# A change to a kernel

A Trainium2 kernel in Tile for eight cores. Each change is traced through the code before it is run; then its result is given, and at the end why.

## The inputs

From the reference program:

~~~python
kernel_name = 'mk_conv_preact_d2_conv_nchw512_d53f94'
~~~

The reference program's inputs, by name, type and shape, before any split over the cores:

~~~text
x: bfloat16 [2, 512, 64, 64]
L0_conv_ln_w: bfloat16 [512]
L0_conv_ln_b: bfloat16 [512]
L0_conv_in_proj_w: bfloat16 [2048, 512]
L0_conv_conv_w: bfloat16 [1024, 4]
L0_conv_conv_b: bfloat16 [1024]
L0_conv_x_proj_w: bfloat16 [64, 1024]
L0_conv_dt_proj_w: bfloat16 [1024, 32]
L0_conv_dt_proj_b: bfloat16 [1024]
L0_conv_A_log: bfloat16 [1024, 16]
L0_conv_D_skip: bfloat16 [1024]
L0_conv_out_proj_w: bfloat16 [512, 1024]
L1_conv_w_qkv: bfloat16 [1536, 512]
L1_conv_w_out: bfloat16 [512, 512]
L1_conv_b_out: bfloat16 [512]
~~~

## The kernel

This version passes the check below. Parts that the changes do not touch are left out, as marked.

~~~python
import concourse.bass as bass
import concourse.tile as tile
from contextlib import ExitStack
from concourse import mybir
from concourse.libnrt import PhysicalAddress, get_dma_mask_from_physical, logical_to_physical_core_id
from concourse.kernels.custom_comms.mesh import (
    tile_mesh_allgather_device,
    tile_mesh_alltoall_device,
)
BF = mybir.dt.bfloat16
F32 = mybir.dt.float32
H16 = mybir.dt.float16
# ... lines 13 to 20 left out
T = 512
NCH = L // T
N = 16
NP = N // 2
CH = [(0, 2), (2, 2), (4, 2), (6, 2)]
def input_shard_spec():
    return {}
def kernel(tc, ins, outs):
    nc = tc.nc
    PE, V, S, G, SP = nc.tensor, nc.vector, nc.scalar, nc.gpsimd, nc.sync
    with tc.manual_schedule(engines={mybir.EngineType.Activation}):
        body(tc, nc, PE, V, S, G, SP, ins, outs)
def body(tc, nc, PE, V, S, G, SP, ins, outs):
# ... lines 34 to 37 left out
    d0 = (pid % 4) * 256
    pidv = nc.vector.partition_id()
    b4 = (pidv // 4) * 4
    def P0(n):
        return ins["L0_conv_" + n]
    def P1(n):
        return ins["L1_conv_" + n]
    with ExitStack() as top:
        cst = top.enter_context(tc.sbuf_pool(name="cst", bufs=1))
        misc = top.enter_context(tc.psum_pool(name="misc", bufs=2))
        dram = top.enter_context(tc.tile_pool(name="dram", bufs=2, space=bass.MemoryType.DRAM))
        alt = {"pool": None, "i": 0}
        def mps(shape, dt=F32):
            if alt["pool"] is not None:
                alt["i"] += 1
                if alt["i"] % 2:
                    return alt["pool"].tile(shape, dt, tag=alt["tag"], name="m")
            return misc.tile(shape, dt, tag="m", name="m")
        def ctile(shape, dt, name):
            return cst.tile(shape, dt, name=name)
        def rsqrt_eps(dst, src, tmp, eps):
            V.tensor_scalar(tmp, src, 0.0, eps, ALU.max, ALU.add)
            G.tensor_tensor(dst, tmp, mhalf[:, 0:dst.shape[-1]], ALU.pow)
        def lnexp():
            S.preload_act_table_set("natural_log_exp_and_others")
        lnexp()
        late = {}
        bo = ctile([128, 4], F32, "bo")
        eps5 = 1e-5
        mhalf = ctile([128, 8], F32, "mhalf")
        ident = ctile([128, 128], BF, "ident")
        identh = ctile([128, 128], H16, "identh")
        gm = ctile([128, 128], F32, "gm")
        lp = top.enter_context(tc.sbuf_pool(name="late", bufs=1, side="right"))
        x2 = lp.tile([128, 4, 2, T], BF, name="x2")
        pro_st = ExitStack()
        pro = pro_st.enter_context(tc.sbuf_pool(name="pro", bufs=1, side="right"))
        with ExitStack() as ph1:
            big = ph1.enter_context(tc.sbuf_pool(name="big", bufs=1))
            ck = ph1.enter_context(tc.sbuf_pool(name="ck", bufs=2))
            wk = ph1.enter_context(tc.sbuf_pool(name="wk", bufs=3))
            scs = ExitStack()
            sc = scs.enter_context(tc.sbuf_pool(name="sc", bufs=1))
            psb = scs.enter_context(tc.psum_pool(name="psb", bufs=2))
            psy = scs.enter_context(tc.psum_pool(name="psy", bufs=1))
            ddr = ph1.enter_context(tc.tile_pool(name="ddr", bufs=1, space=bass.MemoryType.DRAM))
            alt["pool"] = psb
            alt["tag"] = "bp"
            def bt(shape, dt, name):
                return big.tile(shape, dt, name=name)
            xst = [ck.tile([128, 4, T], BF, name="xst", tag="xq", bufs=3) for _ in range(2)]
            xsv = x[bass.ds(bidx, 1), :, bass.ds((pid % 4) * 16, 16), :].rearrange("b (g p) h w -> p (b g) (h w)", p=128)
            for i in range(2):
                for hf in range(2):
                    SP.dma_start(out=xst[i][:, 2 * hf:2 * hf + 2, :], in_=xsv[:, 2 * hf:2 * hf + 2, i * T:(i + 1) * T])
            xv = x[bass.ds(bidx, 1), :, :, :].rearrange("b (g p) h w -> p (b g) (h w)", p=128)
            state = {p: {} for p in range(NCH)}
            st_c = {c: {} for c in range(len(CH))}
            def load(p, pool=None):
                if pool is None:
                    xc = ck.tile([128, 4, T], BF, name="xc", tag="xc")
                else:
                    xc = sc.tile([128, 4, T], BF, name="xcp", tag="cbc", bufs=8)
                SP.dma_start(out=xc[:], in_=xv[:, :, p * T:(p + 1) * T])
# ... lines 102 to 108 stand in the diff
            V.memset(wsel[:, bass.ds(b4, 4)], 1.0)
            V.memset(mhalf[:], -0.5)
            V.memset(ident[:], 1.0)
            G.affine_select(out=ident[:], in_=ident[:], pattern=[[-1, 128]], compare_op=ALU.is_equal,
                            fill=0.0, base=0, channel_multiplier=1)
            V.memset(gm[:], 1.0 / 16.0)
            G.affine_select(out=gm[:], in_=gm[:], pattern=[[-16, 8], [0, 16]], compare_op=ALU.is_ge,
                            fill=0.0, base=0, channel_multiplier=1)
            G.affine_select(out=gm[:], in_=gm[:], pattern=[[16, 8], [0, 16]], compare_op=ALU.is_ge,
                            fill=0.0, base=15, channel_multiplier=-1)
            o512 = pro.tile([128, 128], F32, name="o512")
            V.memset(o512[:], 1.0 / 512.0)
            onesh = bt([128, 128], H16, "onesh")
            V.memset(onesh[:], 1.0)
            hlast = bt([128, 2, N], BF, "hlast")
            V.memset(hlast[:], 0.0)
            wdt = pro.tile([128, 2, 128], BF, name="wdt")
            V.memset(wdt[:], 0.0)
            rwt = [bt([128, T], H16, f"rw{i}") for i in range(2)]
# ... lines 128 to 133 stand in the diff
            bst1 = pro.tile([128, 3, 2, 6], F32, name="bst1")
            mv1 = pro.tile([128, 3, 2], F32, name="mv1")
            junk = psb.tile([128, T], F32, name="junk", tag="bp")
            s3h = bt([128, 2, 2], F32, "s3h")
            for i in range(2):
                for cb in range(3):
                    V.bn_stats(bst1[:, cb, i, :], xst[i][:, cb, :])
                S.activation(junk[:], xst[i][:, 3, :], AF.Copy, accum_out=s3h[:, 0, i:i + 1])
                S.activation(junk[:], xst[i][:, 3, :], AF.Square, accum_out=s3h[:, 1, i:i + 1])
            for cb in range(3):
                V.bn_aggr(mv1[:, cb, :], bst1[:, cb, :, :])
            sq1 = bt([128, 3], F32, "sq1")
            V.tensor_mul(sq1[:], mv1[:, :, 0], mv1[:, :, 0])
            V.tensor_copy(stq[:, 0, 0:3], mv1[:, :, 0])
            V.tensor_add(stq[:, 1, 0:3], mv1[:, :, 1], sq1[:])
            s3 = bt([128, 2], F32, "s3")
            V.tensor_add(s3[:], s3h[:, :, 0], s3h[:, :, 1])
            V.tensor_scalar(stq[:, :, 3], s3[:], 1.0 / 1024, None, ALU.mult)
            sta1 = pro.tile([128, 8, 8], F32, name="sta1")
# ... lines 153 to 181 stand in the diff
            dgd = [ddr.tile([128 * 2049], H16, name=f"dgd{j}") for j in range(NP)]
            def zero(j):
                SP.dma_start(out=dgd[j][0:128 * 2048].rearrange("(p f) -> p f", f=2048), in_=zt[:].rearrange("p a b c -> p (a b c)"))
            for j in range(2, NP):
                zero(j)
            V.tensor_copy(identh[:], ident[:])
            selB = bt([128, N], H16, "selB")
            V.tensor_add(selB[:], ident[:, 32:48], ident[:, 96:112])
            selC = bt([128, N], H16, "selC")
            V.tensor_add(selC[:], ident[:, 48:64], ident[:, 112:128])
            def transpose_to(dst_list, src_list, eng):
                ps = mps([128, 128 * len(src_list)], BF)
                for i, s_ in enumerate(src_list):
                    PE.transpose(ps[0:s_.shape[1], i * 128:i * 128 + s_.shape[0]], s_, ident[0:s_.shape[0], 0:s_.shape[0]])
                for dst, sl in dst_list:
                    if eng == "v":
                        V.tensor_copy(dst, ps[sl])
                    else:
                        S.activation(dst, ps[sl], AF.Copy)
            warmer = {"ps": psy.tile([128, 2 * T], F32, name="y"), "mm": (ident, xst[0])}
            def warm(n):
                ps = warmer["ps"] if "ps" in warmer else misc.tile([128, T], F32, tag="m", name="m")
                lhs, rhs = warmer["mm"]
                for _ in range(n):
                    PE.matmul(ps[:, 0:T], lhs[:], rhs[:, 0, :], start=True, stop=True)
            wT = pro.tile([128, 4, 512], BF, name="wT")
            wxpT = bt([128, 2, 64], H16, "wxpT")
            wdtT = bt([128, 2, 128], H16, "wdtT")
            A = alog
            cdg = bt([128, 2, 4, 128], H16, "cdg")
            ddg = bt([128, 2, 128], H16, "ddg")
# ... lines 213 to 234 stand in the diff
                else:
                    xq = sc.tile([128, 4, T], BF, name="xqp", tag="cbc", bufs=8)
                xc = state[p]["xc"]
                if eng == "v":
                    V.tensor_mul(xq[:], xc[:], xc[:])
                elif eng == "g":
                    G.tensor_tensor(xq[:], xc[:], xc[:], ALU.mult)
                else:
                    S.activation(xq[:], xc[:], AF.Square)
# ... lines 244 to 249 stand in the diff
            V.tensor_reduce(out=st4[:], in_=st8[:].rearrange("p r f -> p f r"), axis=AX.X, op=ALU.add)
            gps = mps([128, 8])
            PE.matmul(gps[:], gm[:], st4[:], start=True, stop=True)
            warm(5)
            mE = bt([128, 8], F32, "mE")
            V.tensor_scalar(mE[:], gps[:], 0.25, None, ALU.mult)
            m2 = bt([128, 4], F32, "m2")
            V.tensor_mul(m2[:], mE[:, 0:4], mE[:, 0:4])
            var = bt([128, 4], F32, "var")
            V.tensor_sub(var[:], mE[:, 4:8], m2[:])
# ... lines 260 to 265 stand in the diff
            PE.matmul(ops[:], o512[:], oo[:], start=True, stop=True)
            scc = bt([128, 4, 3], BF, "scc")
            V.tensor_scalar(scc[:, :, 0], sg, 1.0 / 512, None, ALU.mult)
            V.scalar_tensor_tensor(scc[:, :, 1], sg, 2.0 / 512, oo[:, 0:4], ALU.mult, ALU.mult)
            V.scalar_tensor_tensor(scc[:, :, 2], sg, 1.0 / 512, sg, ALU.mult, ALU.mult)
            O12 = bt([128, 3], F32, "O12")
            V.tensor_reduce(out=O12[:], in_=ops[:].rearrange("p (a b) -> p a b", a=3), axis=AX.X, op=ALU.add)
            isb = bt([128, 1], F32, "isb")
            V.reciprocal(isb[:], O12[:, 2:3])
# ... lines 275 to 302 stand in the diff
                for tb in range(4):
                    for cb in range(4):
                        PE.matmul(ps[:, tb, 0:2], xc[:, cb, tb * 128:(tb + 1) * 128], scc[:, cb, 0:2], start=cb == 0, stop=cb == 3)
                    for cb in range(4):
                        PE.matmul(ps[:, tb, 2:3], xq[:, cb, tb * 128:(tb + 1) * 128], scc[:, cb, 2:3], start=cb == 0, stop=cb == 3)
                state[p]["lps"] = ps
            def ln_d(p):
                ps = state[p]["lps"]
                ts = wk.tile([128, 4, 4], F32, name="ts", bufs=4)
                mu, e2, nv = ts[:, 0, :], ts[:, 1, :], ts[:, 2, :]
                V.tensor_reduce(out=e2, in_=ps[:, :, 1:3], axis=AX.X, op=ALU.add)
                V.tensor_scalar(mu, ps[:, :, 0], O12[:, 0:1], None, ALU.add)
                V.scalar_tensor_tensor(nv, mu, -1.0, mu, ALU.mult, ALU.mult)
                V.scalar_tensor_tensor(nv, e2, O12[:, 1:2], nv, ALU.add, ALU.add)
                V.tensor_scalar(nv, nv, 0.0, eps5, ALU.max, ALU.add)
# ... lines 318 to 332 stand in the diff
                rp = mps([128, T])
                PE.matmul(rp[:], onesh[:], dgr[:].rearrange("p a b -> p (a b)"), start=True, stop=True)
                rwp = mps([2, T])
                for tb in range(4):
                    PE.matmul(rwp[:, tb * 128:(tb + 1) * 128], rr2[:, tb, :], identh[:], start=True, stop=True)
                def e():
                    rb = ck.tile([128, T], H16, name="rb", bufs=2)
                    S.activation(rb[:], rp[:], AF.Copy)
                    rw = rwt[p % 2]
                    S.activation(rw[0:2, :], rwp[:], AF.Copy)
                    state[p].update(rb=rb, rw=rw)
                return e
            def mkxr(p, parts=1):
                xr = ck.tile([128, 4, T], H16, name="xr", tag="xq", bufs=3)
                w_ = 4 // parts
                for i in range(0, 4, w_):
                    V.tensor_tensor(xr[:, i:i + w_, :], state[p]["xc"][:, i:i + w_, :],
                                    state[p]["rb"][:].unsqueeze(1).to_broadcast([128, w_, T]), ALU.mult)
                state[p].update(xr=xr)
            def inproj(p, o):
                s_ = state[p]
                q = mps([128, T])
                for cb in range(4):
                    PE.matmul(q[:], wTs[:, cb, o * 128:(o + 1) * 128], s_["xr"][:, cb, :], start=cb == 0, stop=False)
                PE.matmul(q[:], c12[:, o * 128:(o + 1) * 128], s_["rw"][:], start=False, stop=True)
                return q
            def cstart(c):
                s_ = st_c[c]
                s_["xs"] = ck.tile([128, 2, 2 * T], H16, name="xs", tag="xs")
                s_["zs"] = ck.tile([128, 2, 2 * T], H16, name="zs", tag="zs")
            ev = {}
            def mkxin(p):
                xi = ck.tile([128, 2, T + 3], H16, name="xin")
                if p == 0:
                    V.memset(xi[:, :, 0:3], 0.0)
                else:
                    S.activation(xi[:, :, 0:3], state[p - 1]["xin"][:, :, T:T + 3], AF.Copy)
# ... lines 370 to 379 stand in the diff
                for j in range(4):
                    PE.matmul(q[:], cdg[:, k, j, :], xi[:, k, j:j + T], start=j == 0, stop=j == 3)
                return lambda: S.activation(st_c[c]["xs"][:, k, i * T:(i + 1) * T], q[:], fn, bias=cb_[:, k:k + 1])
            def silu_x(c):
                W = CH[c][1] * T
                for k in range(2):
                    t_ = st_c[c]["xs"]
                    S.activation(t_[:, k, 0:W], t_[:, k, 0:W], AF.Silu)
            def silu_z(c):
                W = CH[c][1] * T
                for k in range(2):
                    t_ = st_c[c]["zs"]
                    S.activation(t_[:, k, 0:W], t_[:, k, 0:W], AF.Silu)
            def xproj(c, i):
                s_ = st_c[c]
                if i == 0:
                    s_["xd"] = ck.tile([64, 2 * T], H16, name="xd", tag="sm", bufs=2)
                xs = s_["xs"]
                q = mps([64, T])
                for k in range(2):
                    PE.matmul(q[:], wxpT[:, k, :], xs[:, k, i * T:(i + 1) * T], start=k == 0, stop=k == 1)
                def e():
                    S.activation(s_["xd"][:, i * T:(i + 1) * T], q[:], AF.Copy)
                    if c == 0:
                        xgather(c, i, i + 1)
                    elif i == CH[c][1] - 1:
                        xgather(c, 0, i + 1)
                return e
            def xgather(c, i0, i1):
                s_ = st_c[c]
                cs = slice(i0 * T, i1 * T)
                agd = dram.tile([8, 64, (i1 - i0) * T], H16, name=f"agd{i1 - i0}")
                tile_mesh_allgather_device(tc, agd[:], s_["xd"][:, cs], "R p c -> S R p c", replica_groups=RG, stream="xd")
                if i0 == 0:
                    s_["pd"] = ck.tile([128, 2, 2 * T], H16, name="pd", bufs=1)
                SP.dma_start(out=s_["pd"][:, :, cs],
                             in_=agd[bass.ds(bidx * 4, 4), :, :].rearrange("(j r) p c -> (r p) j c", j=2))
            def bmm(c):
                np_ = CH[c][1]
                s_ = st_c[c]
                pd = s_["pd"]
                q = mps([128, 8, N])
                for tb in range(4 * np_):
                    for j in range(2):
                        PE.matmul(q[:, tb, :], pd[:, j, tb * 128:(tb + 1) * 128], selB[:], start=j == 0, stop=j == 1)
                s_["bT"] = ck.tile([128, 8, N], H16, name="bT", bufs=1)
                return lambda: S.activation(s_["bT"][:, 0:4 * np_, :], q[:, 0:4 * np_, :], AF.Copy)
            def cmm(c, i):
                np_ = CH[c][1]
                s_ = st_c[c]
                pd = s_["pd"]
                if i == 0:
                    s_["cc"] = ck.tile([N, 2 * T], BF, name="cc", tag="sm", bufs=2)
                q = mps([N, T])
                for j in range(2):
                    PE.matmul(q[:], selC[:], pd[:, j, i * T:(i + 1) * T], start=j == 0, stop=j == 1)
                def e():
                    if c == 0:
                        V.tensor_copy(s_["cc"][:, i * T:(i + 1) * T], q[:])
                    else:
                        S.activation(s_["cc"][:, i * T:(i + 1) * T], q[:], AF.Copy)
                    if i == np_ - 1:
                        s_["cd"] = dram.tile([N, 2 * T], BF, name="cd")
                        SP.dma_start(out=s_["cd"][:, 0:np_ * T], in_=s_["cc"][:, 0:np_ * T])
                return e
            def dtmm(c, k, i, fn=AF.Identity):
                s_ = st_c[c]
                if i == 0:
                    s_.setdefault("delta", []).append(ck.tile([128, 2 * T], F32, name="delta", tag="delta", bufs=3))
                q = mps([128, T])
                for j in range(2):
                    PE.matmul(q[:], wdtT[:, k, :], s_["pd"][:, j, i * T:(i + 1) * T], start=j == 0, stop=j == 1)
                return lambda: S.activation(s_["delta"][k][:, i * T:(i + 1) * T], q[:], fn, bias=dtb[:, k:k + 1])
            def splus(c):
                W = CH[c][1] * T
                for k in range(2):
                    d_ = st_c[c]["delta"][k]
                    S.activation(d_[:, 0:W], d_[:, 0:W], AF.Softplus)
                lnexp()
            def mkdu(c, k, eng=None, i=None):
                s_ = st_c[c]
                W = CH[c][1] * T
                if i is not None:
                    if i == 0:
                        s_["du"] = [ck.tile([128, 2 * T], H16, name="du", tag="sm", bufs=2)]
                    cs = slice(i * T, (i + 1) * T)
                    V.tensor_tensor(s_["du"][k][:, cs], s_["delta"][k][:, cs], s_["xs"][:, k, cs], ALU.mult)
                    return
                du = ck.tile([128, 2 * T], H16, name="du", tag="sm", bufs=2)
                (eng or V).tensor_tensor(du[:, 0:W], s_["delta"][k][:, 0:W], s_["xs"][:, k, 0:W], ALU.mult)
                s_.setdefault("du", []).append(du)
            def mkduT(c, k, eng="s"):
                s_ = st_c[c]
                np_ = CH[c][1]
                du = s_["du"][k]
                pt = mps([128, 8, 128], H16)
                for tb in range(4 * np_):
                    PE.transpose(pt[:, tb, :], du[:, tb * 128:(tb + 1) * 128], identh[:])
                def e():
                    duT = ck.tile([128, 8, 128], H16, name="duT", bufs=3)
                    if eng == "v":
                        V.tensor_copy(duT[:, 0:4 * np_, :], pt[:, 0:4 * np_, :])
                    else:
                        S.activation(duT[:, 0:4 * np_, :], pt[:, 0:4 * np_, :], AF.Copy)
                    s_.setdefault("duT", []).append(duT)
                return e
            def bcl(c, j, direct=False):
                p0, np_ = CH[c]
                s_ = st_c[c]
                W = np_ * T
                tb = 4 * np_
                dg = sc.tile([128, 2, 8, 128], H16, name="dg", bufs=8)
                if direct:
                    for i in range(2):
                        n = 2 * j + i
                        G.affine_select(out=dg[:, i, 0:tb, :], in_=s_["bT"][:, 0:tb, n:n + 1].to_broadcast([128, tb, 128]),
                                        pattern=[[0, tb], [1, 128]], compare_op=ALU.is_equal, fill=0.0, base=0,
                                        channel_multiplier=-1)
                else:
                    dv = dgd[j][:].rearrange("(p f) -> p f", f=2049)[:, 0:2048].rearrange("p (i t f) -> p i t f", i=2, f=128)[:, :, 0:tb, 0]
                    for i in range(2):
                        SP.dma_start(out=dv[:, i, :], in_=s_["bT"][:, 0:tb, 2 * j + i])
# ... lines 502 to 510 left out
            def flush():
                c, k, n, g_ = pend.pop(0)
                np_ = CH[c][1]
# ... lines 514 to 522 left out
            def gate(c, k):
                np_ = CH[c][1]
                s_ = st_c[c]
                W = np_ * T
# ... lines 527 to 532 left out
            def main(c, hooks):
                np_ = CH[c][1]
                s_ = st_c[c]
                W = np_ * T
                for st in range(2 * N):
# ... lines 538 to 542 left out
                    dg = s_["dg"][n // 2]
# ... lines 544 to 559 left out
            def xoload(c):
                p0, np_ = CH[c]
# ... lines 562 to 568 left out
            def post(c, b, oh):
                p0, np_ = CH[c]
                ya, xo = st_c[c]["ya"], st_c[c]["xo"]
                woT = late["woT"]
                W = np_ * 64
# ... lines 574 to 583 left out
            def open_late():
# ... lines 585 to 587 left out
                lq = ph1.enter_context(tc.sbuf_pool(name="lq", bufs=1, side="right", reuse_waits="tile"))
# ... lines 589 to 603 left out
            def w2tr(j, cb):
                if cb == 0:
                    late["w2", j] = ck.tile([128, 4, 512], H16, name="w2T", tag="xq", bufs=3) if j < 3 else \
                        ck.tile([128, 4, 512], H16, name="w2T", tag="pd", bufs=1)
# ... lines 608 to 611 left out
            def early_stats():
                for i in range(8):
                    src = x2[:, i % 4, i // 4, 0:CH[-1][0] * 64]
                    S.activation(jk[:, 0:CH[-1][0] * 64], src, AF.Copy, accum_out=so[:, 0, i:i + 1])
                    S.activation(jk[:, 0:CH[-1][0] * 64], src, AF.Square, accum_out=so[:, 1, i:i + 1])
            def phase2():
                w2 = ph1.enter_context(tc.sbuf_pool(name="w2", bufs=1, reuse_waits="tile"))
# ... lines 619 to 632 left out
                c, np_, W = NC_ - 1, CH[-1][1], CH[-1][1] * 64
# ... lines 634 to 753 left out
                def ipart(b):
# ... lines 755 to 760 left out
                    for r_ in range(8):
                        PE.matmul(p[:].rearrange("p a b -> p (a b)"), ident[:], cxv[:, r_, 0:256], start=r_ == 0, stop=r_ == 7)
                    for h in range(2):
                        ps_ = slice(h * 64, h * 64 + 64)
                        V.tensor_tensor(bd[b][ps_, :, h * 64:h * 64 + 64], p[ps_, :, :],
                                        rs[ps_, :].unsqueeze(2).to_broadcast([64, 4, 64]), ALU.mult)
                def opart(b):
                    oh = w2.tile([128, 4, T], H16, name="oh", tag=f"xn{b}")
                    for o in range(4):
                        p = qps([128, T])
                        PE.matmul(p[:], bd[b][:, o, :], B[b]["qs"][:, o, :], start=True, stop=True)
                        S.activation(oh[:, o, :], p[:], AF.Copy)
                    B[b]["oh"] = oh
                def ypart(b):
                    oh = B[b]["oh"]
                    yf[b] = ck.tile([128, 4, T], BF, name="yf", tag="xs")
                    for o in range(4):
                        p = qps([128, T])
                        for cb in range(4):
                            PE.matmul(p[:], wo2T[:, cb, o * 128:(o + 1) * 128], oh[:, cb, :], start=cb == 0, stop=cb == 3)
                        V.scalar_tensor_tensor(yf[b][:, o, :], p[:], bo[:, o:o + 1], x2[:, o, b, :], ALU.add, ALU.add)
                def send(cc, b):
                    fb = fin[4 * b:4 * b + 4]
                    for arm in tc.SwitchCoreId([mybir.EngineType.Pool, mybir.EngineType.SP, mybir.EngineType.DVE]):
# ... lines 785 to 791 left out
                        else:
# ... lines 793 to 795 left out
                            for o in range(4):
                                cc.wait_inc(cc.sems[4 * b + o], inc, acquire=[fb[o][:]])
                                for hf in range(2):
                                    st = stg[(8 * b + 2 * o + hf) % len(stg)]
                                    cs = slice(hf * 256, hf * 256 + 256)
                                    V.tensor_copy(st[:, :, 0, :], yf[b][:, o, cs].rearrange("p (c f) -> p c f", f=64))
                                    V.tensor_copy(st[:, :, 1:8, :], fb[o][:, 1:8, cs].rearrange("p r (c f) -> p c r f", f=64))
                                    SP.dma_start(out=ov[:, o, b, hf * 2048:hf * 2048 + 2048], in_=st[:].rearrange("p c r f -> p (c r f)"))
# ... lines 804 to 817 left out
                opart(0)
                cpart(1)
                cgather(1)
                with tc.collective(replica_groups=RG, shared_outs=[f_[:] for f_ in fin], sems=8) as cc:
                    ypart(0)
                    ipart(1)
                    send(cc, 0)
                    qpart(1)
                    opart(1)
                    ypart(1)
                    send(cc, 1)
            ov = out[:, :, :, :].rearrange("b (g p) h w -> p g b (h w)", p=128)
# ... lines 830 to 889 stand in the diff
                bcl(0, j)
            pst.close()
            open_late()
            NC_ = len(CH)
            with tc.manual_schedule(engines={mybir.EngineType.PE, mybir.EngineType.DVE}):
                for c in range(NC_):
                    hooks, first = {}, {}
                    def at(s_, f, *a):
                        hooks.setdefault(s_, []).append(lambda: f(*a))
                    def unit(s_, f, *a, lag=1):
                        box = []
# ... lines 901 to 903 left out
                    at(3, mkdu, c, 1, G)
                    unit(6, mkduT, c, 1)
                    if d < NC_:
# ... lines 907 to 909 left out
                        for i in range(nq):
                            q = q0 + i
                            at(i, mkxr, q)
                            at(2 + 2 * i, mkxin, q)
                            for o in range(2):
                                unit(2 + 2 * i + o, xin, q, o)
                                unit(6 + 2 * i + o, conv, d, i, o)
                                unit(11 + 4 * i + o, zin, d, i, o, lag=2 - o)
                        at(12, silu_x, d)
                        at(12, lnexp)
                        for i in range(nq):
                            unit(13 + i, xproj, d, i)
                        unit(19 + w, bmm, d)
                        for i in range(nq):
                            unit(20 + w + i, cmm, d, i)
# ... lines 925 to 933 left out
                        unit(30, mkduT, d, 0)
                    if e < NC_:
                        r0, nr = CH[e]
                        for i in range(nr):
                            r_ = r0 + i
                            at(2 + i, load, r_)
                            at(14 + 4 * i, square, r_, "s")
                            at(17 + 3 * i, ln_a, r_)
                            at(18 + 3 * i, ln_d, r_)
                            at(26 + w, ln_e, r_)
                            unit(29 + i, ln_c, r_)
# ... lines 945 to 953 left out
                    if c == NC_ - 1:
                        warmer["mm"] = None
                        for j in range(4):
                            at(8 * j - 8 if j > 1 else 0, w2load, j)
                            for cb in range(4):
                                unit(3 + 7 * j + cb, w2tr, j, cb)
                        for st_ in range(28, 2 * N):
                            at(st_, lambda: warmer.update(mm=(identh, late["w2", 0])))
# ... lines 962 to 973 left out
~~~

## The check

Each version is built for the chip and then run in the instruction-level simulator with its race detector on. The run must end, and the outputs must be finite and agree with the reference within bounds. A version can fail by a data race, a semaphore race, a deadlock, NaN or inf, wrong values, a read of memory that it has not written, or a refusal by the build. The simulator fills memory that was never written with NaN and refuses most reads of bytes that still belong to an earlier tile. Tile gives a tile its slot at its first write; tiles of one tag take their slots in the order in which the code first writes them, while other ready work may be reordered; a deadlock over slots is found when the kernel is built. The race detector takes semaphore waits and drains, with what follows from them, as order. Queue order serves between TensorE's matmuls and transposes, except in the row-tile case below; on another engine it does not order a compute instruction's write after an earlier compute instruction's read, whatever the distance. It also counts as data races, when nothing orders them, two engines on one PSUM bank and 32-partition quadrant, reads included; two matmuls from different row tiles of one tiling mode into one bank and quadrant; and two Pool instructions in which different Q7 cores both read or both write the same 16 partitions, the cores being counted from each operand's start partition. A wait on an engine's compute instruction covers its earlier compute instructions. Most reads of SBUF or PSUM bytes last written under another tensor's name are refused, padding included.

## Change 1, to the kernel above

~~~diff
--- before.py
+++ after.py
@@ -102,7 +102,17 @@
                 state[p]["xc"] = xc
             pst = ExitStack()
             pst.enter_context(tc.manual_schedule(engines={mybir.EngineType.PE, mybir.EngineType.DVE, mybir.EngineType.SP}))
+            def loadb(src, shape, name):
+                t = bt(shape, BF, name + "_b")
+                SP.dma_start(out=t[:], in_=src)
+                return t, bt(shape, F32, name)
+            alog_b, alog = loadb(P0("A_log")[bass.ds(d0, 256), :].rearrange("(k p) n -> p k n", p=128), [128, 2, N], "alog")
             load(0)
+            lnw_b, lnw = loadb(P0("ln_w")[:].rearrange("(g p) -> p g", p=128), [128, 4], "lnw")
+            lnb_b = bt([128, 4], BF, "lnb_b")
+            SP.dma_start(out=lnb_b[:], in_=P0("ln_b")[:].rearrange("(g p) -> p g", p=128))
+            cw_b, cw = loadb(P0("conv_w")[bass.ds(d0, 256), :].rearrange("(k p) n -> p k n", p=128), [128, 2, 4], "cw")
+            cb_b, cb_ = loadb(P0("conv_b")[bass.ds(d0, 256)].rearrange("(k p) -> p k", p=128), [128, 2], "cbias")
             load(1)
             wsel = pro.tile([128, 8], F32, name="wsel")
             V.memset(wsel[:], 0.0)
@@ -128,6 +138,8 @@
             c12 = bt([128, 512], H16, "c12")
             for t_ in rwt + [c12]:
                 V.memset(t_[:], 0.0)
+            for t_ in rwt:
+                V.memset(t_[0:3, :], 1.0)
             zt = sc.tile([128, 2, 8, 128], H16, name="zt", tag="dg", bufs=8)
             V.memset(zt[:], 0.0)
             stq = bt([128, 2, 4], F32, "stq")
@@ -153,29 +165,19 @@
             tile_mesh_allgather_device(tc, sta1[:], stq[:].rearrange("p a b -> p (a b)"), "R p f -> S p R f", replica_groups=RG)
             hold = ddr.tile([128 * 8], F32, name="hold")
             SP.dma_start(out=hold[:].rearrange("(p f) -> p f", p=128), in_=stq[:].rearrange("p a b -> p (a b)"))
-            def loadb(src, shape, name):
-                t = bt(shape, BF, name + "_b")
-                SP.dma_start(out=t[:], in_=src)
-                return t, bt(shape, F32, name)
             wsrc = ck.tile([128, 4, 512], BF, name="wsrc", tag="xq", bufs=3)
             SP.dma_start(out=wsrc[:, 0:2, :],
                          in_=P0("in_proj_w")[bass.ds(d0, 256), :].rearrange("(k p) c -> p k c", p=128))
             SP.dma_start(out=wsrc[:, 2:4, :],
                          in_=P0("in_proj_w")[bass.ds(d0 + 1024, 256), :].rearrange("(k p) c -> p k c", p=128))
-            lnw_b, lnw = loadb(P0("ln_w")[:].rearrange("(g p) -> p g", p=128), [128, 4], "lnw")
-            lnb_b = bt([128, 4], BF, "lnb_b")
-            SP.dma_start(out=lnb_b[:], in_=P0("ln_b")[:].rearrange("(g p) -> p g", p=128))
             wxp = pro.tile([64, 256], BF, name="wxp")
             SP.dma_start(out=wxp[:], in_=P0("x_proj_w")[:, bass.ds(d0, 256)])
             for q in range(2):
                 SP.dma_start(out=wdt[:, :, q * 64:q * 64 + 32],
                              in_=P0("dt_proj_w")[bass.ds(d0, 256), :].rearrange("(k p) r -> p k r", p=128))
-            cw_b, cw = loadb(P0("conv_w")[bass.ds(d0, 256), :].rearrange("(k p) n -> p k n", p=128), [128, 2, 4], "cw")
-            cb_b, cb_ = loadb(P0("conv_b")[bass.ds(d0, 256)].rearrange("(k p) -> p k", p=128), [128, 2], "cbias")
             load(2, sc)
             load(3, sc)
             dtb_b, dtb = loadb(P0("dt_proj_b")[bass.ds(d0, 256)].rearrange("(k p) -> p k", p=128), [128, 2], "dtb")
-            alog_b, alog = loadb(P0("A_log")[bass.ds(d0, 256), :].rearrange("(k p) n -> p k n", p=128), [128, 2, N], "alog")
             dsk_b, dsk = loadb(P0("D_skip")[bass.ds(d0, 256)].rearrange("(k p) -> p k", p=128), [128, 2], "dsk")
             bob = bt([128, 4], BF, "bob")
             SP.dma_start(out=bob[:], in_=P1("b_out")[:].rearrange("(g p) -> p g", p=128))
@@ -213,22 +215,23 @@
             def wtrans(cb):
                 transpose_to([(wT[:, cb, :], (slice(None), slice(0, 512)))],
                              [wsrc[:, o, cb * 128:(cb + 1) * 128] for o in range(4)], "s")
-            def small_weights():
-                V.tensor_copy(cw[:], cw_b[:])
-                V.tensor_copy(cb_[:], cb_b[:])
+            def conv_weights():
+                G.tensor_copy(cw[:], cw_b[:])
+                G.tensor_copy(cb_[:], cb_b[:])
+                for k in range(2):
+                    for j in range(4):
+                        G.tensor_scalar(cdg[:, k, j, :], ident[:], cw[:, k, j:j + 1], None, ALU.mult)
+            def proj_weights():
                 for k in range(2):
                     transpose_to([(wxpT[:, k, :], (slice(None), slice(0, 64)))], [wxp[:, k * 128:(k + 1) * 128]], "v")
                 for k in range(2):
-                    for j in range(4):
-                        V.tensor_scalar(cdg[:, k, j, :], ident[:], cw[:, k, j:j + 1], None, ALU.mult)
+                    transpose_to([(wdtT[:, k, :], (slice(None), slice(0, 128)))], [wdt[:, k, :]], "v")
+            def small_weights():
+                G.tensor_copy(dtb[:], dtb_b[:])
+                G.tensor_copy(dsk[:], dsk_b[:])
+                G.tensor_copy(bo[:], bob[:])
                 for k in range(2):
-                    transpose_to([(wdtT[:, k, :], (slice(None), slice(0, 128)))], [wdt[:, k, :]], "v")
-                V.tensor_copy(dtb[:], dtb_b[:])
-                V.tensor_copy(alog[:], alog_b[:])
-                V.tensor_copy(dsk[:], dsk_b[:])
-                V.tensor_copy(bo[:], bob[:])
-                for k in range(2):
-                    V.tensor_scalar(ddg[:, k, :], ident[:], dsk[:, k:k + 1], None, ALU.mult)
+                    G.tensor_scalar(ddg[:, k, :], ident[:], dsk[:, k:k + 1], None, ALU.mult)
             def square(p, eng, pool=None):
                 if pool is None:
                     xq = ck.tile([128, 4, T], BF, name="xq", tag="xq", bufs=3)
@@ -244,6 +247,10 @@
                 state[p]["xq"] = xq
             warm(10)
             square(0, "v")
+            V.tensor_copy(alog[:], alog_b[:])
+            S.activation(A[:], alog[:], AF.Exp)
+            S.preload_act_table_set("silu_and_others")
+            V.tensor_copy(lnw[:], lnw_b[:])
             st8 = pro.tile([128, 8, 8], F32, name="st8")
             V.tensor_tensor(st8[:], sta1[:], wsel[:].unsqueeze(2).to_broadcast([128, 8, 8]), ALU.mult)
             st4 = bt([128, 8], F32, "st4")
@@ -260,6 +267,8 @@
             oo = bt([128, 12], F32, "oo")
             sg = oo[:, 8:12]
             rsqrt_eps(sg, var[:], var[:], eps5)
+            square(1, "v")
+            V.tensor_scalar(A[:], A[:], -1.0, None, ALU.mult)
             V.scalar_tensor_tensor(oo[:, 0:4], mE[:, 0:4], -1.0, sg, ALU.mult, ALU.mult)
             V.tensor_mul(oo[:, 4:8], oo[:, 0:4], oo[:, 0:4])
             ops = mps([128, 12])
@@ -275,28 +284,21 @@
             isb2 = bt([128, 1], F32, "isb2")
             V.tensor_mul(isb2[:], isb[:], isb[:])
             lws = bt([128, 4], F32, "lws")
-            l2 = bt([128, 4, 2], BF, "l2")
+            l2 = bt([128, 4, 3], BF, "l2")
             wTs = big.tile([128, 4, 512], H16, name="wTs", tag="wTs")
-            c3 = bt([128, 4], F32, "c3")
-            def wscale():
-                V.tensor_copy(lnw[:], lnw_b[:])
+            def wprep():
                 V.scalar_tensor_tensor(lws[:], lnw[:], isb[:], sg, ALU.mult, ALU.mult)
-                for cb in range(4):
-                    wtrans(cb)
-                    V.tensor_scalar(wTs[:, cb, :], wT[:, cb, :], lws[:, cb:cb + 1], None, ALU.mult)
                 V.tensor_scalar(l2[:, :, 0], lnw[:], -1.0, None, ALU.mult)
                 V.tensor_mul(l2[:, :, 1], lnw[:], oo[:, 0:4])
+                V.tensor_scalar(l2[:, :, 2], lnb_b[:], O12[:, 2:3], None, ALU.mult)
+            def wscale():
+                for cb in range(4):
+                    V.tensor_scalar(wTs[:, cb, :], wT[:, cb, :], lws[:, cb:cb + 1], None, ALU.mult)
             def wconst():
-                c12p = mps([2, 512])
+                c12p = mps([3, 512])
                 for cb in range(4):
                     PE.matmul(c12p[:], l2[:, cb, :], wT[:, cb, :], start=cb == 0, stop=cb == 3)
-                S.activation(c12[0:2, :], c12p[:], AF.Copy, scale=isb[0:2, :])
-                c3p = mps([128, 4])
-                for o in range(4):
-                    for cb in range(4):
-                        PE.matmul(c3p[:, o:o + 1], wT[:, cb, o * 128:(o + 1) * 128], lnb_b[:, cb:cb + 1],
-                                  start=cb == 0, stop=cb == 3)
-                S.activation(c3[:], c3p[:], AF.Copy)
+                S.activation(c12[0:3, :], c12p[:], AF.Copy, scale=isb[0:3, :])
             def ln_a(p):
                 xc, xq = state[p]["xc"], state[p]["xq"]
                 ps = mps([128, 4, 3])
@@ -318,15 +320,16 @@
                 V.tensor_scalar(nv, nv, isb2[:], None, ALU.mult)
                 G.tensor_tensor(ts[:, 3, :], nv, mhalf[:, 0:4], ALU.pow)
                 state[p]["ts"] = ts
-            def ln_e(p):
+            def ln_e(p, E=None):
+                E = E or V
                 ts = state[p]["ts"]
                 mu, r = ts[:, 0, :], ts[:, 3, :]
                 rr2 = wk.tile([128, 4, 2], H16, name="rr2", bufs=4)
-                V.tensor_mul(rr2[:, :, 0], mu, r)
-                V.tensor_copy(rr2[:, :, 1], r)
                 dgr = wk.tile([128, 4, 128], H16, name="dgr", bufs=2)
                 for tb in range(4):
-                    V.tensor_scalar(dgr[:, tb, :], identh[:], r[:, tb:tb + 1], None, ALU.mult)
+                    E.tensor_scalar(dgr[:, tb, :], identh[:], r[:, tb:tb + 1], None, ALU.mult)
+                E.tensor_tensor(rr2[:, :, 0], mu, r, ALU.mult)
+                E.tensor_copy(rr2[:, :, 1], r)
                 state[p].update(rr2=rr2, dgr=dgr)
             def ln_c(p):
                 rr2, dgr = state[p]["rr2"], state[p]["dgr"]
@@ -370,10 +373,10 @@
                 state[p]["xin"] = xi
             def xin(p, o):
                 q = inproj(p, o)
-                return lambda: S.activation(state[p]["xin"][:, o, 3:3 + T], q[:], AF.Identity, bias=c3[:, o:o + 1])
-            def zin(c, i, k, fn=AF.Identity):
+                return lambda: S.activation(state[p]["xin"][:, o, 3:3 + T], q[:], AF.Copy)
+            def zin(c, i, k, fn=AF.Copy):
                 q = inproj(CH[c][0] + i, 2 + k)
-                return lambda: S.activation(st_c[c]["zs"][:, k, i * T:(i + 1) * T], q[:], fn, bias=c3[:, 2 + k:3 + k])
+                return lambda: S.activation(st_c[c]["zs"][:, k, i * T:(i + 1) * T], q[:], fn)
             def conv(c, i, k, fn=AF.Identity):
                 xi = state[CH[c][0] + i]["xin"]
                 q = mps([128, T])
@@ -830,60 +833,64 @@
             def now(f):
                 f()
             ln_a(0)
+            ln_a(1)
             ln_d(0)
+            for cb in range(4):
+                wtrans(cb)
+            ln_d(1)
+            wprep()
             ln_e(0)
+            ln_e(1, G)
+            warm(2)
+            ec0 = ln_c(0)
             wscale()
-            now(ln_c(0))
-            square(1, "v")
+            now(ec0)
             wconst()
-            ln_a(1)
+            conv_weights()
             mkxr(0, 2)
-            ln_d(1)
-            ln_e(1)
+            now(ln_c(1))
+            mkxr(1, 2)
             mkxin(0)
             cstart(0)
-            xin0 = [xin(0, 0)]
-            now(xin0[0])
-            now(ln_c(1))
-            mkxr(1)
-            now(xin(0, 1))
-            small_weights()
-            S.activation(A[:], alog[:], AF.Exp)
-            S.preload_act_table_set("silu_and_others")
-            V.tensor_scalar(A[:], A[:], -1.0, None, ALU.mult)
+            for o in range(2):
+                now(xin(0, o))
+            proj_weights()
             mkxin(1)
             for o in range(2):
                 now(xin(1, o))
+            small_weights()
             square(2, "v", sc)
             square(3, "v", sc)
             for i in range(2):
                 for k in range(2):
                     now(conv(0, i, k, AF.Silu))
                 now(xproj(0, i))
-            for i in range(2):
-                for k in range(2):
-                    now(zin(0, i, k, AF.Silu))
-            for j in range(2):
-                zero(j)
             for p in (2, 3):
                 ln_a(p)
                 ln_d(p)
+            for p in (2, 3):
                 ln_e(p)
+            for k in range(2):
+                now(zin(0, 0, k, AF.Silu))
             for p in (2, 3):
                 now(ln_c(p))
+            for k in range(2):
+                now(zin(0, 1, k, AF.Silu))
             S.preload_act_table_set("softplus")
+            for j in range(2):
+                zero(j)
             warm(6)
+            now(cmm(0, 0))
             for k in range(2):
                 now(dtmm(0, k, 0, AF.Softplus))
             mkdu(0, 0, i=0)
             now(bmm(0))
             now(dtmm(0, 0, 1, AF.Softplus))
             mkdu(0, 0, i=1)
-            now(cmm(0, 0))
+            now(cmm(0, 1))
             now(dtmm(0, 1, 1, AF.Softplus))
             lnexp()
             now(mkduT(0, 0, "v"))
-            now(cmm(0, 1))
             bcl(0, 0, True)
             bcl(0, 1, True)
             for j in range(2, NP):
~~~

### Trace

1. The diff, in order.
- Hunk 1: `loadb` moves up; the DMAs of `alog_b`, `lnw_b`, `lnb_b`, `cw_b`, `cb_b` go beside `load(0)` on SP; tiles in `big`.
- Hunk 2: partitions 0 to 2 of both `rwt` tiles are set to 1.0.
- Hunk 3: the old places of those loads are removed; `wsrc` (tag "xq") stays.
- Hunk 4: `small_weights` splits in three, with casts and diagonals on Pool.
- Hunk 5: `alog`, Exp, the silu table and `lnw` move to just after `square(0, "v")`.
- Hunk 6: `square(1, "v")` and the negation of `A` move to just after `rsqrt_eps`.
- Hunk 7: `l2` grows to [128, 4, 3], `c12p` to [3, 512]; `c3` goes; `wprep` is split from `wscale`.
- Hunk 8: `ln_e` takes an engine.
- Hunk 9: `xin` and `zin` lose their bias.
- Hunk 10: the prologue is reordered, with a new `warm(2)`.

2. Hunk 1. Are the names ready at the first call? `d0`, `P0`, `bt`, `N` and `SP` all exist above. `cb_` and `cw` are only destination tiles here. Each `bt` name is its own tag, and the set of `big` tiles shrinks by `c3`. The matter closes at `t = bt(shape, BF, name + "_b")`.

3. Hunks 2 and 7, the bias as a third row. `c12` row 2 is isb · Σ l2[:, :, 2]·wT, with l2[:, :, 2] = lnb · O12[:, 2:3], and `V.reciprocal(isb[:], O12[:, 2:3])` gives isb = 1/O12[2]. The factors cancel, leaving Σ lnb·w, which is the old `c3`. Does anything overwrite row 2 of `rw`? `S.activation(rw[0:2, :], rwp[:], AF.Copy)` writes rows 0 and 1 only, so row 2 remains 1.0. Rows 3 to 127 are zero in both operands. The matmul shapes agree: lhsT [128, 3], output [3, 512] in one 2 KiB bank. The values hold, so dropping the bias in hunk 9 is consistent.

4. Hunk 4. Pool operands: `cw`, `cb_`, `cdg`, `ident`, `dtb`, `dsk`, `bo`, `ddg` are all SBUF, which respects the rule in the Trainium skill's PSUM page that GpSimd cannot touch PSUM. `conv_weights()` precedes the first `conv`, and `small_weights()` the first `dtmm`. Each Q7 core reads its own 16 partitions, since all operands start at partition 0. Closed.

5. Hunk 5. `A = alog`, so Exp is in place on ScalarE after the V copy; the table at that moment is the one set by `lnexp()`. After the silu preload the prologue asks ScalarE only for Copy, then Silu. The Trainium skill's ScalarE page says cheap functions such as copy are in every set. Closed.

6. Hunk 6, `square(1, "v")`. With `pool=None` it allocates `ck.tile(..., name="xq", tag="xq", bufs=3)`. Is a slot free at its first write? The first writes under tag "xq" run in this order:
- `xst[0]`, slot a (SP).
- `xst[1]`, slot b (SP).
- `wsrc`, slot c (SP).
- xq of p = 0, written by V at `square(0, "v")`: it needs one of the three.
- xq of p = 1, written by V at the moved `square(1, "v")`.

7. For xq0: the readers of `xst[1]` are `bn_stats` and the two ScalarE activations, all earlier, so slot b frees and xq0 takes it. That works. For xq1 the holders are `xst[0]` in a, xq0 in b and `wsrc` in c. One must be released first.

8. Can slot a be released? `warmer` holds `"mm": (ident, xst[0])`, and `warm` issues `PE.matmul(ps[:, 0:T], lhs[:], rhs[:, 0, :], ...)`. A release waits for all accessors. On PE those are `warm(10)`, `warm(5)`, the new `warm(2)` and `warm(6)`. The printed rebindings of `warmer["mm"]` come in the last chunk's block of the loop over c, after all four. Lines 502 to 510, 585 to 587 and others are left out; no printed line rebinds it sooner. So slot a stays held until `warm(6)`, and at best past `warm(2)`. On PE, under `manual_schedule`, `warm(2)` follows `ln_a(1)`.

9. Can slot b be released? xq0 is read by `ln_a(0)`: `PE.matmul(ps[:, tb, 2:3], xq[:, cb, ...], scc[:, cb, 2:3], ...)`. It needs `scc`, written by `V.scalar_tensor_tensor(scc[:, :, 2], ...)`. V is in the manual schedule entered by `pst`, so its order is program order, and all three writes of `scc` come after `square(1, "v")`. V stands at `square(1)` waiting for a slot, so `scc` is never written and `ln_a(0)` never runs.

10. Can slot c be released? `wsrc` is read by `wtrans(cb)`, for cb = 0 to 3, as PE transposes. In the new prologue these follow `ln_a(0)`, `ln_a(1)`, `ln_d(0)`. PE is in manual order too, so they stand behind `ln_a(0)`, which needs `scc`, and behind `ln_a(1)`, which reads xq1 itself. Slot c therefore also waits for V to pass `square(1)`.

11. Is this consistent with the passing version? There the order was `ln_a(0)`, `ln_d(0)`, `ln_e(0)`, `wscale()` (with the `wtrans` calls inside), `ln_c(0)`, then `square(1, "v")`. At that point xq0 and `wsrc` had both been read for the last time, so b and c were free even with a held by `xst[0]`. xq1 took one, `mkxr(0, 2)` the other, and `mkxr(1)` the slot that xq1 left after `ln_a(1)`. Two circulating slots sufficed. The new position asks for a fourth live tile: `xst[0]`, `wsrc`, xq0, xq1 against `bufs=3`.

12. Could xq1 come from elsewhere? Only the calls with `sc` use tag "cbc"; `square(1, "v")` passes no pool. Could V skip ahead? It cannot, because `mybir.EngineType.DVE` is in the list entered by `pst`, which is closed only at `pst.close()` after the prologue. The cycle is closed: V `square(1)` → slot → `ln_a(0)`, `wtrans` or `warm(2)` → `scc` or xq1 → V `square(1)`.

13. Hunk 8. `ln_e(1, G)` runs `tensor_scalar`, `tensor_tensor` and `tensor_copy` on Pool with SBUF operands `ts`, `identh`, `rr2`, `dgr`. `ts[:, 3, :]` was written by Pool on the same partitions, so no other core's bytes are read. `dgr` has `bufs=2`: p = 0 and 1 take two slots, and p = 2 and 3 come after both `ln_c` calls. Closed.

14. Hunk 10, the rest. `cmm(0, 0)` now runs before `dtmm`, and `cc` and `du` share tag "sm" with `bufs=2`. `xd` holds one slot until the second gather has read it; `cc` takes the other, and `du` follows `xd`'s release. The gather does not depend on `du`, so this one does not cycle.

15. Weighing. The arithmetic, tables and Pool moves hold up. The slot cycle on tag "xq" at the moved `square(1, "v")` rests on the fixed orders of V and PE and on `xst[0]` being kept by later `warm` calls, so it does not depend on timing. The forecast is a deadlock over slots, found when the kernel is built. The remaining doubt is a rebinding of `warmer["mm"]` in a left-out line, which would free slot a after `warm(5)`.

Verdict before the run: it deadlocks (chance of passing: 10 in 100).

### Result

The version deadlocked.

~~~text
concourse.bass_interp.DeadlockException: Deadlock detected!
Tile xq_309 (needed by I-310, InstTensorTensor from kernel.py::242) is waiting for a slot of tag 'xq' (without tag= or offset=, a tile's tag is its name) of pool 'ck' (bufs=3); all of that tag's slots are held by wsrc_229, xq_283, xst_141.
If the tiles on a line above must be live at the same time, raise bufs= for their tag or give some of them another tag.
Core 0, ins I-311, InstTensorScalarPtr from kernel.py::271 deadlocked waiting for instruction I-310, InstTensorTensor from kernel.py::242 to start in instruction I-311
Core 0, ins I-312, InstTensorScalarPtr from kernel.py::272 deadlocked waiting for instruction I-311, InstTensorScalarPtr from kernel.py::271 to start in instruction I-312
Core 0, ins I-313, InstTensorTensor from kernel.py::273 deadlocked waiting for instruction I-312, InstTensorScalarPtr from kernel.py::272 to complete in instruction I-313
Core 0, ins I-315, InstMatmult from kernel.py::275 deadlocked waiting for instruction I-313, InstTensorTensor from kernel.py::273 to complete in instruction I-315
Core 0, ins I-315, InstMatmult from kernel.py::275 deadlocked waiting for instruction I-312, InstTensorScalarPtr from kernel.py::272 to complete in instruction I-315
Core 0, ins I-317, InstTensorScalarPtr from kernel.py::277 deadlocked waiting for instruction I-313, InstTensorTensor from kernel.py::273 to start in instruction I-317
Core 0, ins I-318, InstTensorScalarPtr from kernel.py::278 deadlocked waiting for instruction I-312, InstTensorScalarPtr from kernel.py::272 to complete in instruction I-318
Core 0, ins I-318, InstTensorScalarPtr from kernel.py::278 deadlocked waiting for instruction I-317, InstTensorScalarPtr from kernel.py::277 to start in instruction I-318
Core 0, ins I-319, InstTensorScalarPtr from kernel.py::279 deadlocked waiting for instruction I-318, InstTensorScalarPtr from kernel.py::278 to start in instruction I-319
Core 0, ins I-321, InstTensorReduce from kernels/t
~~~

## Trying a fix

Steps 6 to 12 found it: `xq_309` is xq1, refused while `wsrc_229`, `xq_283` (xq0) and `xst_141` (`xst[0]`) hold "xq". It needs another tag. Separately, `zin(0, 1, k, AF.Silu)` follows `ln_c(3)`, whose `rwt[p % 2]` overwrites p = 1's rows; it must precede it.

~~~diff
--- before.py
+++ after.py
@@ -268,5 +268,5 @@
             sg = oo[:, 8:12]
             rsqrt_eps(sg, var[:], var[:], eps5)
-            square(1, "v")
+            square(1, "v", sc)
             V.tensor_scalar(A[:], A[:], -1.0, None, ALU.mult)
             V.scalar_tensor_tensor(oo[:, 0:4], mE[:, 0:4], -1.0, sg, ALU.mult, ALU.mult)
@@ -873,8 +873,8 @@
             for k in range(2):
                 now(zin(0, 0, k, AF.Silu))
+            for k in range(2):
+                now(zin(0, 1, k, AF.Silu))
             for p in (2, 3):
                 now(ln_c(p))
-            for k in range(2):
-                now(zin(0, 1, k, AF.Silu))
             S.preload_act_table_set("softplus")
             for j in range(2):
~~~

Tag "cbc" has eight slots; two loads and three squares make five, and xq1 leaves after `ln_a(1)`, so no space is added. `mkxr(0, 2)` and `mkxr(1, 2)` then take the slots of xq0 and `wsrc`. The moved `zin` reads `rwt[1]` before p = 3 rewrites it. Left-out uses of "cbc" and the untested rest of the prologue, such as the order on tag "sm", are the remaining risks; a pass is likely. Chance of passing: 83 in 100.

The patched version passed the check.

The run confirms that moving xq1 to tag "cbc" cures the slot deadlock; the patched version was not run on a chip. `square(1, "v", sc)` keeps its early place and gives up one "cbc" slot until `ln_a(1)`. Another tag was not the only cure, as "It needs another tag" may suggest: the old place after the `wtrans` calls would also do, with `ln_a(1)`, `ln_d(1)` and `ln_e(1, G)` moved behind it too, and so would a fourth "xq" slot if the space allows it. The `zin` hunk was not tested alone: it rests on the code, and gives up running both `ln_c` calls before `zin(0, 1, ...)`. More `rwt` tiles could have kept that order. Left-out uses of "cbc" were only named as a risk.

## Why change 1 failed

The rule, as the message states it, is that a new tile waits until its tag has a free slot. It deadlocks when every holder's last use stands behind the waiting write, here through the fixed orders of VectorE and PE. Before the change, `square(1, "v")` came after `ln_a(0)` and the `wtrans` calls, so two slots could already be freed.

On a chip. The build stops while the instructions are being ordered, so no program exists and nothing reaches a chip.

The trace in hindsight. The forecast was right. Steps 7 to 10 decided it, and step 12 closed the cycle. Step 5 is false in "the prologue asks ScalarE only for Copy, then Silu": the prologue also runs `dtmm` with `AF.Softplus`, after `S.preload_act_table_set("softplus")`; the table conclusion stands. Step 15's doubt about an unseen rebinding of `warmer["mm"]` is settled by the message, since `xst_141` is among the holders. Step 15's "The arithmetic, tables and Pool moves hold up" passes over hunk 10's order: `ln_c(3)` rewrites `rwt[1]` before `zin(0, 1, ...)` reads it for p = 1. The deadlock came first, so no run showed the values that this order gives; the patched version removes it.

To carry over. When a first write of a rotating tag is moved earlier, list the tiles holding that tag's slots at the new place. If no slot is free there, check that at least one holder's last use can run without the moved instruction, counting uses kept through a stored reference such as `warmer["mm"]`. Check likewise that a buffer reused by index, such as `rwt[p % 2]`, is not rewritten before its last reader in the new order.
